# A change to a kernel

A Trainium2 kernel in Tile for eight cores. Each change is traced through the code before it is run; then its result is given, and at the end why.

## The inputs

From the reference program:

~~~python
kernel_name = 'mk_rec_standalone_d1_rec_r8_e3acd2'
_drawn_inputs = setup_float32
def setup_float32(seed: int=0):
    np.random.seed(seed)
    _w = jnp.asarray
    def _rec_inputs():
        import jax
        import jax.numpy as jnp
        _rk = jax.random.key(0)
        r_x0 = -0.000292821 + 1.00034 * jax.random.normal(jax.random.fold_in(_rk, 1), (512, 32, 64), jnp.float32)
        return r_x0
    r_x0 = _rec_inputs()
    def _L0_rec_setup():
        import jax, jax.numpy as jnp
        import numpy as np
        BATCH, FIELD, EMB = (256, 32, 64)
        LAYER_SIZES = [64, 64, 64]
        OUT_DIM = 1
        FINAL_DIM = sum(LAYER_SIZES)
        def _cin_layer(W, b, xk, x0):
            return jnp.einsum('ohm,bhd,bmd->bod', W, xk, x0) + b[None, :, None]
        key = jax.random.key(0)
        ks = jax.random.split(key, 10)
        inp = {'x0': jax.random.normal(ks[0], (BATCH, FIELD, EMB), dtype=jnp.float32), 'W1': jax.random.normal(ks[1], (LAYER_SIZES[0], FIELD, FIELD), dtype=jnp.float32) * 0.05, 'b1': jax.random.normal(ks[2], (LAYER_SIZES[0],), dtype=jnp.float32) * 0.05, 'W2': jax.random.normal(ks[3], (LAYER_SIZES[1], LAYER_SIZES[0], FIELD), dtype=jnp.float32) * 0.05, 'b2': jax.random.normal(ks[4], (LAYER_SIZES[1],), dtype=jnp.float32) * 0.05, 'W3': jax.random.normal(ks[5], (LAYER_SIZES[2], LAYER_SIZES[1], FIELD), dtype=jnp.float32) * 0.05, 'b3': jax.random.normal(ks[6], (LAYER_SIZES[2],), dtype=jnp.float32) * 0.05, 'W_out': jax.random.normal(ks[7], (FINAL_DIM, OUT_DIM), dtype=jnp.float32) * 0.05, 'b_out': jax.random.normal(ks[8], (OUT_DIM,), dtype=jnp.float32) * 0.05}
        return inp
    _L0_rec_all = _L0_rec_setup()
    _L0_rec_in = {k: v for k, v in _L0_rec_all.items() if k in ('W1', 'b1', 'W2', 'b2', 'W3', 'b3', 'W_out', 'b_out')}
    del _L0_rec_all
    return {'r_x0': r_x0, 'L0_rec_W1': _L0_rec_in['W1'], 'L0_rec_b1': _L0_rec_in['b1'], 'L0_rec_W2': _L0_rec_in['W2'], 'L0_rec_b2': _L0_rec_in['b2'], 'L0_rec_W3': _L0_rec_in['W3'], 'L0_rec_b3': _L0_rec_in['b3'], 'L0_rec_W_out': _L0_rec_in['W_out'], 'L0_rec_b_out': _L0_rec_in['b_out']}
def setup_float32(seed=0):
    import zlib
    import numpy as np
    out = dict(_drawn_inputs(seed))
    spreads = {}
    factors = {'L0_rec_b2': 6.441}
    for name, (base, spread) in spreads.items():
        noise = np.random.default_rng([zlib.crc32(name.encode()), seed]).standard_normal(out[name].shape)
        drawn = base * np.exp(spread * noise) if base else spread * noise
        out[name] = jnp.asarray(drawn.astype(out[name].dtype))
    for name, factor in factors.items():
        out[name] = (out[name] * factor).astype(out[name].dtype)
    return out
def setup_inputs():
    return {k: jnp.asarray(v).astype(jnp.bfloat16) for k, v in setup_float32(0).items()}
~~~

## The kernel

This version passes the check below.

~~~python
from concourse import bass, mybir
BF = mybir.dt.bfloat16
F32 = mybir.dt.float32
ALU = mybir.AluOpType
ACTF = mybir.ActivationFunctionType
def input_shard_spec():
    return {"r_x0": (("core_a", "core_b", "hbm"), None, None)}
def kernel(tc, ins, outs):
    nc = tc.nc
    x = ins["r_x0"]
    W1, W2, W3 = ins["L0_rec_W1"], ins["L0_rec_W2"], ins["L0_rec_W3"]
    b1, b2, b3 = ins["L0_rec_b1"], ins["L0_rec_b2"], ins["L0_rec_b3"]
    wo, bo = ins["L0_rec_W_out"], ins["L0_rec_b_out"]
    out = outs[0]
    PE, DVE, ACT, POOL = nc.tensor, nc.vector, nc.scalar, nc.gpsimd
    with (
        tc.sbuf_pool(name="sb", bufs=1) as sb,
        tc.psum_pool(name="pe", bufs=2) as pe,
        tc.psum_pool(name="pm", bufs=4) as pm,
        tc.tile_pool(name="dr", bufs=1, space=bass.MemoryType.DRAM) as dr,
    ):
        X = sb.tile([128, 1024], BF, name="X")
        xv = x[:, :, :].rearrange("(b q) h d -> (q h) b d", q=4)
        Xd = [dr.tile([128, 512], BF, name=f"Xd{c}") for c in range(2)]
        W3s = sb.tile([64, 2048], BF, name="W3s")
        W1s = sb.tile([64, 1024], BF, name="W1s")
        W2x = sb.tile([64, 4096], BF, name="W2x")
        wcol = sb.tile([64, 3], BF, name="wcol")
        bcol = sb.tile([64, 3], BF, name="bcol")
        b2d = sb.tile([128, 1], BF, name="b2d")
        w1d = sb.tile([128, 1], BF, name="w1d")
        boc = sb.tile([64, 1], BF, name="boc")
        XB = sb.tile([128, 4, 1024], BF, name="XB")
        XA = [sb.tile([128, 4, 1024], BF, name=f"XA{t}") for t in range(2)]
        F = [sb.tile([128, 4, 1024], BF, name=f"F{t}") for t in range(4)]
        XX = sb.tile([128, 1024], BF, name="XX")
        cols = [slice(512 * c, 512 * c + 512) for c in range(2)]
        def view(t, rows, off, dims):
            a = t[rows]
            return bass.AP(a.tensor, a.offset + off, [a.ap[0]] + dims)
        I32 = sb.tile([128, 32], BF, name="I32")
        I24 = sb.tile([128, 2, 24], BF, name="I24")
        I2 = sb.tile([128, 64], BF, name="I2")
        I2h = sb.tile([128, 64], BF, name="I2h")
        S64 = sb.tile([128, 64], BF, name="S64")
        I4 = mybir.dt.int32
        D1 = sb.tile([128, 64], I4, name="D1")
        E1 = sb.tile([128, 32], I4, name="E1")
        E2 = sb.tile([128, 64], I4, name="E2")
        E3 = sb.tile([128, 1], I4, name="E3")
        D2 = sb.tile([128, 64], F32, name="D2")
        ge = sb.tile([128, 64], F32, name="ge")
        one1 = sb.tile([128, 1], F32, name="one1")
        mkh = sb.tile([128, 2], BF, name="mkh")
        mk1 = sb.tile([128, 1], F32, name="mk1")
        B2 = sb.tile([128, 2], BF, name="B2")
        BD = sb.tile([128, 2], F32, name="BD")
        mask4 = sb.tile([128, 4], BF, name="mask4")
        c64 = sb.tile([64, 32], F32, name="c64")
        L = sb.tile([128, 256], BF, name="L")
        RA = sb.tile([128, 2, 128], BF, name="RA")
        def load_x(c, eng):
            eng.dma_start(
                out=X[:, cols[c]].rearrange("p (b d) -> p b d", d=64), in_=xv[:, 8 * c : 8 * c + 8, :],
            )
        def load_xb(q, c, eng):
            eng.dma_start(
                out=XB[:, q, cols[c]],
                in_=Xd[c][32 * q + 16 : 32 * q + 32, :].unsqueeze(0).to_broadcast([8, 16, 512]),
            )
        def load_xa(t, q, c, eng):
            eng.dma_start(
                out=XA[t][:, q, cols[c]],
                in_=X[32 * q + 8 * t : 32 * q + 8 * t + 8, cols[c]].unsqueeze(1).to_broadcast([8, 16, 512]),
            )
        SP, AQ = nc.sync, nc.scalar
        order = tc.manual_schedule()
        order.__enter__()
        I32v = I32[:].rearrange("p (f i) -> p f i", f=2)
        ALL = slice(0, 128)
        o64 = slice(0, 64)
        w1v = W1s[:].rearrange("o (i j) -> o i j", j=32)
        w1t = W1s[:].rearrange("o (i j) -> o j i", j=32)
        mine = sb.tile([2, 32], BF, name="mine")
        every = sb.tile([2, 8, 32], BF, name="every")
        warm = sb.tile([128, 512], BF, name="warm")
        LT = sb.tile([128, 2, 128], BF, name="LT")
        AH = sb.tile([128, 4, 64], BF, name="AH")
        AR = sb.tile([128, 4, 64], BF, name="AR")
        GH = sb.tile([64, 512], BF, name="GH")
        GDH = sb.tile([64, 128], BF, name="GDH")
        SH = sb.tile([64, 2, 16, 24], BF, name="SH")
        DH = sb.tile([128, 64], BF, name="DH")
        V3m = sb.tile([128, 32], BF, name="V3m")
        V3s = sb.tile([64, 34], BF, name="V3s")
        V3v = V3s[:].rearrange("o (h k) -> o h k", h=2)
        SW = sb.tile([128, 16, 17], BF, name="SW")
        SWf = SW[:].rearrange("p i j -> p (i j)")
        GO = sb.tile([128, 256], BF, name="GO")
        GOv = GO[:].rearrange("p (a b) -> p a b", a=16)
        GR = sb.tile([128, 2, 4, 16], BF, name="GR")
        SS = sb.tile([128, 16, 24], BF, name="SS")
        GDU = sb.tile([128, 2, 4, 2, 16], BF, name="GDU")
        gduv = GDU[:].rearrange("p z r f c -> p z (r f c)")
        DU = sb.tile([128, 2, 64], BF, name="DU")
        C4 = sb.tile([128, 4], BF, name="C4")
        CB = sb.tile([64, 2], F32, name="CB")
        t1 = sb.tile([64, 1], F32, name="t1")
        t2 = sb.tile([64, 1], F32, name="t2")
        t3 = sb.tile([64, 1], F32, name="t3")
        Hs = [sb.tile([128, 2, 512], BF, name=f"Hs{c}") for c in range(2)]
        P = [sb.tile([128, 2, 512], BF, name=f"P{c}") for c in range(2)]
        load_x(0, SP)
        AQ.dma_start(out=W1s[:], in_=W1[:, :, :].rearrange("o a b -> o (a b)"))
        SP.dma_start(out=Xd[0][:].rearrange("p (b d) -> p b d", d=64), in_=xv[:, 0:8, :])
        AQ.dma_start(out=W3s[:], in_=W3[:, :, :].rearrange("o a b -> o (a b)"))
        SP.dma_start(out=W2x[:, 0:2048], in_=W2[:, :, :].rearrange("o a b -> o (a b)"))
        load_x(1, AQ)
        DVE.memset(warm[:], 0.0)
        for t, step in ((D1, -1), (D2, -2)):
            POOL.iota(
                t[:], pattern=[[step, 64]], base=128, channel_multiplier=1, allow_small_or_imprecise_dtypes=True
            )
        POOL.dma_start(out=wcol[:], in_=wo[:, :].rearrange("(t o) u -> o (t u)", o=64))
        POOL.dma_start(out=bcol[:, 0:1], in_=b1[:].unsqueeze(1))
        cc_cm = tc.collective(replica_groups=[list(range(8))], shared_outs=[every[:]], sems=1)
        cc = cc_cm.__enter__()
        (recv,) = cc.sems
        w_ps = pm.tile([128, 512], F32, name="w_ps", tag="m")
        def fill(n):
            for _ in range(n):
                PE.matmul(w_ps[:], lhsT=warm[:, 0:128], rhs=warm[:], start=True, stop=True)
        fill(5)
        DVE.tensor_scalar(out=E1[:], in0=D1[:, 0:32], scalar1=31, scalar2=None, op0=ALU.bitwise_and)
        DVE.tensor_scalar(out=I32[:], in0=E1[:], scalar1=0.0, scalar2=None, op0=ALU.is_equal)
        DVE.tensor_copy(I24[:, :, 0:16], I32v)
        DVE.tensor_copy(I24[:, :, 16:24], I32v[:, :, 0:8])
        for t in range(2):
            DVE.tensor_tensor(
                out=L[:, 128 * t : 128 * t + 128].rearrange("p (f s i) -> p f s i", f=2, s=4),
                in0=I32v.unsqueeze(2).to_broadcast([128, 2, 4, 16]),
                in1=view(I24, ALL, 4 * t + 1, [[24, 2], [1, 4], [1, 16]]), op=ALU.add,
            )
        DVE.memset(L[:, 248:256], 0.0)
        DVE.tensor_scalar(out=one1[:], in0=D1[:, 0:1], scalar1=248.0, scalar2=None, op0=ALU.is_ge)
        lt_ps = pm.tile([128, 2, 128], F32, name="lt_ps", tag="m")
        for t in range(2):
            PE.matmul(
                lt_ps[:, t, :], lhsT=L[0:32, 128 * t : 128 * t + 128],
                rhs=I32[0:32, :].unsqueeze(1).to_broadcast([32, 4, 32]), start=True, stop=True,
            )
        ACT.mul(LT[:], lt_ps[:], -1.0)
        fill(1)
        DVE.tensor_scalar(out=E2[:], in0=D1[:], scalar1=63, scalar2=None, op0=ALU.bitwise_and)
        DVE.tensor_scalar(out=E3[:], in0=D1[:, 0:1], scalar1=1, scalar2=None, op0=ALU.bitwise_and)
        DVE.tensor_scalar(out=I2[:], in0=E2[:], scalar1=0.0, scalar2=None, op0=ALU.is_equal)
        DVE.tensor_scalar(out=I2h[:], in0=I2[:], scalar1=0.5, scalar2=None, op0=ALU.mult)
        DVE.tensor_copy(
            RA[:].rearrange("p t (a b) -> p (t a) b", b=16), I32[:, 0:16].unsqueeze(2).to_broadcast([128, 16, 16])
        )
        for kh in range(2):
            DVE.tensor_scalar(
                out=mkh[:, kh : kh + 1], in0=E3[:], scalar1=float(kh), scalar2=None, op0=ALU.is_equal
            )
        DVE.tensor_scalar(out=ge[:], in0=D2[:], scalar1=128.0, scalar2=None, op0=ALU.is_ge)
        DVE.scalar_tensor_tensor(out=S64[:], in0=D2[:], scalar=129.0, in1=ge[:], op0=ALU.is_le, op1=ALU.mult)
        def square(c, t, q):
            e = pe.tile([128, 512], F32, name="ea", tag="ea")
            PE.matmul(
                e[:], lhsT=L[32 * q : 32 * q + 32, 128 * (t - 2) : 128 * (t - 2) + 128],
                rhs=X[32 * q : 32 * q + 32, cols[c]], start=True, stop=True,
            )
            if t == 2:
                ACT.activation(F[t][:, q, cols[c]], e[:], ACTF.Square)
            else:
                ACT.activation(F[t][0:121, q, cols[c]], e[0:121, :], ACTF.Square, bias=one1[0:121, :])
        def spread(c, q):
            e = pe.tile([128, 512], F32, name="ed", tag="ed")
            PE.matmul(
                e[:], lhsT=RA[32 * q : 32 * q + 32, 1, :], rhs=X[32 * q : 32 * q + 32, cols[c]],
                start=True, stop=True,
            )
            DVE.tensor_tensor(out=F[1][:, q, cols[c]], in0=e[:], in1=XB[:, q, cols[c]], op=ALU.mult)
        def product(c, t, q):
            DVE.tensor_tensor(
                out=F[t][:, q, cols[c]], in0=XA[t][:, q, cols[c]], in1=XB[:, q, cols[c]], op=ALU.mult
            )
        def xx(c):
            POOL.tensor_tensor(out=XX[:, cols[c]], in0=X[:, cols[c]], in1=X[:, cols[c]], op=ALU.mult)
        accs = {}
        def form_tile(key, c, A, t, first=False, last=False):
            kk = 121 if t == 3 else 128
            if first:
                accs[key] = [pm.tile([128, 512], F32, name="acc", tag="m") for _ in range(2)]
            for q in range(4):
                PE.matmul(
                    accs[key][q // 2][64 * (q % 2) : 64 * (q % 2) + 64, :],
                    lhsT=A[0:kk, t, :], rhs=F[t][0:kk, q, cols[c]], start=first, stop=last,
                )
        def form_small(key, c, wt, src, last=False):
            for q in range(4):
                PE.matmul(
                    accs[key][q // 2][64 * (q % 2) : 64 * (q % 2) + 64, :],
                    lhsT=wt[32 * q : 32 * q + 32, :], rhs=src[32 * q : 32 * q + 32, cols[c]],
                    start=False, stop=last,
                )
        def h_out(c):
            for j in range(2):
                ACT.copy(Hs[c][:, j, :], accs["h", c][j][:])
        def r_out(c):
            for j in range(2):
                DVE.tensor_tensor(out=P[c][:, j, :], in0=accs["r", c][j][:], in1=Hs[c][:, j, :], op=ALU.mult)
        for q in range(4):
            load_xa(0, q, 0, POOL)
        for q in range(4):
            load_xb(q, 0, SP)
        xx(0)
        POOL.dma_start(out=Xd[1][:], in_=X[:, cols[1]])
        for q in range(4):
            load_xa(0, q, 1, SP)
        POOL.dma_start(out=w1d[64:128, :], in_=wo[0:64, :])
        for q in range(4):
            load_xa(1, q, 1, POOL)
        for q in range(4):
            load_xb(q, 1, SP)
        POOL.memset(GDU[:], 0.0)
        POOL.dma_start(out=b2d[:], in_=b2[:].unsqueeze(1).unsqueeze(2).to_broadcast([64, 2, 1]))
        xx(1)
        def sym_off(eng):
            eng.tensor_tensor(
                out=GH[:, 0:256].rearrange("o (a b) -> o a b", a=16),
                in0=w1v[:, 0:16, 16:32], in1=w1t[:, 0:16, 16:32], op=ALU.add,
            )
        sym_off(DVE)
        for j0, n in ((0, 16), (16, 8)):
            DVE.tensor_tensor(
                out=SH[:, :, :, j0 : j0 + n],
                in0=view(W1s, o64, 0, [[16 * 33, 2], [32, 16], [1, n]]),
                in1=view(W1s, o64, 0, [[16 * 33, 2], [1, 16], [32, n]]), op=ALU.add,
            )
        square(0, 2, 0)
        square(0, 2, 1)
        fill(1)
        for f in range(2):
            DVE.tensor_copy(
                GH[:, 256:512].rearrange("o (t f s i) -> o f t s i", t=2, f=2, s=4)[:, f],
                view(SH, o64, 384 * f + 1, [[4, 2], [1, 4], [25, 16]]),
            )
        for f in range(2):
            DVE.memset(GH[:, 384 + 64 * f + 56 : 384 + 64 * f + 64], 0.0)
        DVE.tensor_scalar(out=GH[:, 504:505], in0=bcol[:, 0:1], scalar1=2.0, scalar2=None, op0=ALU.mult)
        DVE.tensor_copy(
            GDH[:].rearrange("o (r i) -> o r i", r=4),
            W1s[:, 0:1024:33].unsqueeze(1).to_broadcast([64, 4, 32]),
        )
        square(0, 2, 2)
        square(0, 2, 3)
        fill(1)
        v3_ps = pm.tile([128, 16], F32, name="v3_ps", tag="m")
        for k0 in range(16):
            PE.matmul(
                v3_ps[:, k0 : k0 + 1], lhsT=W3s[:, k0 : k0 + 127 * 16 + 1 : 16], rhs=wcol[:, 2:3],
                start=True, stop=True,
            )
        DVE.tensor_copy(V3v[:, :, 16:17], wcol[:, 1:2].unsqueeze(1).to_broadcast([64, 2, 1]))
        DVE.tensor_tensor(
            out=V3m[:].rearrange("p (h k) -> p h k", h=2),
            in0=v3_ps[:].unsqueeze(1).to_broadcast([128, 2, 16]),
            in1=mkh[:].unsqueeze(2).to_broadcast([128, 2, 16]), op=ALU.mult,
        )
        square(0, 3, 0)
        square(0, 3, 1)
        fill(2)
        ah_ps = pm.tile([128, 4, 64], F32, name="ah_ps", tag="m")
        for t in range(4):
            PE.matmul(
                ah_ps[:, t, :], lhsT=GH[:, 128 * t : 128 * t + 128],
                rhs=(I2 if t < 2 else I2h)[0:64, :], start=True, stop=True,
            )
        ACT.copy(AH[:], ah_ps[:])
        v3t_ps = pm.tile([64, 32], F32, name="v3t_ps", tag="m")
        PE.matmul(v3t_ps[:], lhsT=S64[:], rhs=V3m[:], start=True, stop=True)
        DVE.tensor_copy(V3v[:, :, 0:16], v3t_ps[:].rearrange("o (h k) -> o h k", h=2))
        DVE.tensor_copy(
            W2x[:, 2048:4096].rearrange("o (h m) -> o h m", m=32)[:, :, 0:16],
            W2x[:, 0:2048].rearrange("o (h m) -> o h m", m=32)[:, :, 16:32],
        )
        square(0, 3, 2)
        square(0, 3, 3)
        fill(2)
        dh_ps = pm.tile([128, 64], F32, name="dh_ps", tag="m")
        PE.matmul(dh_ps[:], lhsT=GDH[:], rhs=I2[0:64, :], start=True, stop=False)
        for t in range(2):
            PE.matmul(dh_ps[:], lhsT=LT[:, t, :], rhs=AH[:, 2 + t, :], start=False, stop=(t == 1))
        product(0, 0, 0)
        DVE.tensor_copy(DH[:], dh_ps[:])
        product(0, 0, 1)
        def fold_mm(j):
            q_ps = pm.tile([128, 8, 34], F32, name=f"q_ps{j}", tag="m")
            for i in range(8):
                m = 8 * j + i
                PE.matmul(q_ps[:, i, :], lhsT=W2x[:, m : m + 127 * 32 + 1 : 32], rhs=V3s[:], start=True, stop=True)
            return q_ps
        def fold_sw(j, q_ps):
            ms = slice(8 * j, 8 * j + 8)
            DVE.tensor_copy(SW[0:64, ms, :], q_ps[0:64, :, 0:17])
            DVE.tensor_copy(SW[64:128, ms, :], q_ps[64:128, :, 17:34])
        def fold_go(j, q_ps):
            ms = slice(8 * j, 8 * j + 8)
            ACT.copy(GOv[0:64, ms, :], q_ps[0:64, :, 17:33])
            ACT.copy(GOv[64:128, :, ms].rearrange("p a b -> p b a"), q_ps[64:128, :, 0:16])
        q0 = fold_mm(0)
        square(1, 2, 0)
        square(1, 2, 1)
        q1 = fold_mm(1)
        fold_go(0, q0)
        fold_sw(0, q0)
        fold_sw(1, q1)
        fold_go(1, q1)
        product(0, 0, 2)
        product(0, 0, 3)
        form_tile(("h", 0), 0, AH, 2, first=True)
        spread(0, 0)
        spread(0, 1)
        form_tile(("h", 0), 0, AH, 3)
        square(1, 2, 2)
        square(1, 2, 3)
        form_small(("h", 0), 0, DH[:], XX)
        spread(0, 2)
        spread(0, 3)
        form_tile(("h", 0), 0, AH, 0)
        square(1, 3, 0)
        square(1, 3, 1)
        for j0, n in ((0, 16), (16, 8)):
            DVE.tensor_tensor(
                out=SS[:, :, j0 : j0 + n], in0=SW[:, :, 0:n],
                in1=SW[:, 0:n, 0:16].rearrange("p i j -> p j i"), op=ALU.add,
            )
        DVE.tensor_copy(GR[:], view(SS, ALL, 1, [[4, 2], [1, 4], [25, 16]]))
        DVE.memset(GR[:, 1, 3, 8:16], 0.0)
        DVE.tensor_scalar(out=GR[64:128, 1, 3, 8:9], in0=w1d[64:128, :], scalar1=2.0, scalar2=None, op0=ALU.mult)
        form_tile(("h", 0), 0, AH, 1, last=True)
        h_out(0)
        square(1, 3, 2)
        square(1, 3, 3)
        for f in range(2):
            ps = slice(64 * f, 64 * f + 64)
            POOL.tensor_copy(GDU[ps, 0, :, f, :], SWf[ps, 0:272:18].unsqueeze(1).to_broadcast([64, 4, 16]))
            POOL.tensor_copy(GDU[ps, 1, :, f, :], SWf[ps, 16:272:17].unsqueeze(1).to_broadcast([64, 4, 16]))
        POOL.dma_start(out=bcol[:, 1:2], in_=b2[:].unsqueeze(1))
        POOL.dma_start(out=bcol[:, 2:3], in_=b3[:].unsqueeze(1))
        POOL.dma_start(out=boc[:], in_=bo[:].unsqueeze(1).to_broadcast([64, 1]))
        ar_ps = pm.tile([128, 2, 64], F32, name="ar_ps", tag="m")
        for t in range(2):
            PE.matmul(ar_ps[:, t, :], lhsT=GO[:, 128 * t : 128 * t + 128], rhs=I2[:], start=True, stop=True)
        ACT.copy(AR[:, 0:2, :], ar_ps[:])
        ar2_ps = pm.tile([128, 2, 64], F32, name="ar2_ps", tag="m")
        for t in range(2):
            for f in range(2):
                ps = slice(64 * f, 64 * f + 64)
                PE.matmul(
                    ar2_ps[ps, t, :], lhsT=GR[ps, t, :, :].rearrange("p s i -> p (s i)"), rhs=I2h[ps, :],
                    start=True, stop=True,
                )
        ACT.copy(AR[:, 2:4, :], ar2_ps[:])
        for q in range(2):
            product(1, 0, q)
        form_tile(("h", 1), 1, AH, 2, first=True)
        du_ps = pe.tile([128, 2, 64], F32, name="du_ps", tag="ed")
        PE.matmul(du_ps[:, 1, :], lhsT=gduv[:, 1, :], rhs=I2[:], start=True, stop=True)
        PE.matmul(du_ps[:, 0, :], lhsT=gduv[:, 0, :], rhs=I2[:], start=True, stop=False)
        for t in range(2):
            PE.matmul(du_ps[:, 0, :], lhsT=LT[:, t, :], rhs=AR[:, 2 + t, :], start=False, stop=(t == 1))
        DVE.tensor_copy(DU[:], du_ps[:])
        form_tile(("h", 1), 1, AH, 3)
        form_small(("h", 1), 1, DH[:], XX)
        c_ps = pe.tile([128, 1], F32, name="c_ps", tag="ed")
        for r in range(4):
            PE.matmul(c_ps[32 * r : 32 * r + 32, :], lhsT=V3m[:], rhs=b2d[:], start=True, stop=True)
        for t in (B2, BD):
            POOL.memset(t[:], 0.0)
            POOL.memset(t[0:64, 0:1], 1.0)
            POOL.memset(t[64:128, 1:2], 1.0)
        POOL.memset(mask4[:], 0.0)
        for q in range(4):
            POOL.memset(mask4[32 * q : 32 * q + 32, q : q + 1], 1.0)
        POOL.memset(c64[:], 64.0)
        POOL.tensor_tensor(out=t1[:], in0=wcol[:, 1:2], in1=bcol[:, 1:2], op=ALU.mult)
        POOL.tensor_tensor(out=t2[:], in0=wcol[:, 2:3], in1=bcol[:, 2:3], op=ALU.mult)
        POOL.tensor_tensor(out=t3[:], in0=t1[:], in1=t2[:], op=ALU.add)
        for q in range(4):
            if q >= 2:
                product(1, 0, q)
        for q in range(4):
            product(1, 1, q)
        def r_forms(c):
            for t in (2, 3):
                form_tile(("r", c), c, AR, t, first=(t == 2))
            form_small(("r", c), c, DU[:, 0, :], XX)
            form_small(("r", c), c, DU[:, 1, :], X)
            form_tile(("r", c), c, AR, 0)
            form_tile(("r", c), c, AR, 1, last=True)
        r_forms(0)
        r_out(0)
        form_tile(("h", 1), 1, AH, 0)
        form_tile(("h", 1), 1, AH, 1, last=True)
        h_out(1)
        DVE.tensor_scalar(out=C4[:], in0=mask4[:], scalar1=c_ps[:], scalar2=None, op0=ALU.mult)
        DVE.scalar_tensor_tensor(
            out=CB[:], in0=boc[:].to_broadcast([64, 2]), scalar=1.0 / 4096.0,
            in1=t3[:].to_broadcast([64, 2]), op0=ALU.mult, op1=ALU.add,
        )
        r_forms(1)
        r_out(1)
        z = pe.tile([128, 8, 4], F32, name="z", tag="ed")
        for cj in range(8):
            PE.matmul(
                z[:, cj, :], lhsT=X[:, 128 * cj : 128 * cj + 128], rhs=C4[:],
                start=(cj == 0), stop=False, skip_group_check=True,
            )
        for c in range(2):
            for j in range(2):
                for k in range(4):
                    PE.matmul(
                        z[:, 4 * c + k, 2 * j : 2 * j + 2], lhsT=P[c][:, j, 128 * k : 128 * k + 128], rhs=B2[:],
                        start=False, stop=True, skip_group_check=True,
                    )
        Zs = sb.tile([128, 32], F32, name="Zs")
        DVE.tensor_copy(Zs[:], z[:].rearrange("p a b -> p (a b)"))
        y_ps = pe.tile([2, 32], F32, name="y_ps", tag="ea")
        PE.matmul(y_ps[:], lhsT=CB[:], rhs=c64[:], start=True, stop=False)
        PE.matmul(y_ps[:], lhsT=BD[:], rhs=Zs[:], start=False, stop=True)
        DVE.tensor_copy(mine[:], y_ps[:])
        cc.remote_dma_broadcast_einops(every[:], mine[:], remote_sem=recv, repeat="R p f -> S p R f")
        cc.wait_inc(recv, 16, acquire=[every[:]])
        cc_cm.__exit__(None, None, None)
        nc.sync.dma_start(
            out=out[:, :].rearrange("(r l q) u -> l r (q u)", l=2, q=4),
            in_=every[:].rearrange("l r (k q) -> l (r k) q", q=4),
        )
        order.__exit__(None, None, None)
~~~

## The check

Each version is built for the chip and then run in the instruction-level simulator with its race detector on. The run must end, and the outputs must be finite and agree with the reference within bounds. A version can fail by a data race, a semaphore race, a deadlock, NaN or inf, wrong values, a read of memory that it has not written, or a refusal by the build. The simulator fills memory that was never written with NaN and refuses most reads of bytes that still belong to an earlier tile. Tile gives a tile its slot at its first write; tiles of one tag take their slots in the order in which the code first writes them, while other ready work may be reordered; a deadlock over slots is found when the kernel is built.

## Change 1, to the kernel above

~~~diff
--- before.py
+++ after.py
@@ -28,7 +28,8 @@
         wcol = sb.tile([64, 3], BF, name="wcol")
         bcol = sb.tile([64, 3], BF, name="bcol")
         b2d = sb.tile([128, 1], BF, name="b2d")
-        w1d = sb.tile([128, 1], BF, name="w1d")
+        bw = sb.tile([128, 2], BF, name="bw")
+        bwf = sb.tile([128, 2], F32, name="bwf")
         boc = sb.tile([64, 1], BF, name="boc")
         XB = sb.tile([128, 4, 1024], BF, name="XB")
         XA = [sb.tile([128, 4, 1024], BF, name=f"XA{t}") for t in range(2)]
@@ -50,7 +51,6 @@
         E3 = sb.tile([128, 1], I4, name="E3")
         D2 = sb.tile([128, 64], F32, name="D2")
         ge = sb.tile([128, 64], F32, name="ge")
-        one1 = sb.tile([128, 1], F32, name="one1")
         mkh = sb.tile([128, 2], BF, name="mkh")
         mk1 = sb.tile([128, 1], F32, name="mk1")
         B2 = sb.tile([128, 2], BF, name="B2")
@@ -111,18 +111,24 @@
         Hs = [sb.tile([128, 2, 512], BF, name=f"Hs{c}") for c in range(2)]
         P = [sb.tile([128, 2, 512], BF, name=f"P{c}") for c in range(2)]
         load_x(0, SP)
-        AQ.dma_start(out=W1s[:], in_=W1[:, :, :].rearrange("o a b -> o (a b)"))
+        SP.dma_start(out=W1s[:], in_=W1[:, :, :].rearrange("o a b -> o (a b)"))
         SP.dma_start(out=Xd[0][:].rearrange("p (b d) -> p b d", d=64), in_=xv[:, 0:8, :])
-        AQ.dma_start(out=W3s[:], in_=W3[:, :, :].rearrange("o a b -> o (a b)"))
+        SP.dma_start(out=W3s[:], in_=W3[:, :, :].rearrange("o a b -> o (a b)"))
         SP.dma_start(out=W2x[:, 0:2048], in_=W2[:, :, :].rearrange("o a b -> o (a b)"))
-        load_x(1, AQ)
-        DVE.memset(warm[:], 0.0)
-        for t, step in ((D1, -1), (D2, -2)):
+        load_x(1, SP)
+        Lz = sb.tile([128, 4, 256], BF, name="Lz")
+        DVE.memset(Lz[:], 0.0)
+        def ramp(t, step):
             POOL.iota(
                 t[:], pattern=[[step, 64]], base=128, channel_multiplier=1, allow_small_or_imprecise_dtypes=True
             )
+        ramp(D1, -1)
+        POOL.memset(warm[:], 0.0)
+        ramp(D2, -2)
         POOL.dma_start(out=wcol[:], in_=wo[:, :].rearrange("(t o) u -> o (t u)", o=64))
-        POOL.dma_start(out=bcol[:, 0:1], in_=b1[:].unsqueeze(1))
+        POOL.dma_start(out=b2d[:], in_=b2[:].unsqueeze(1).unsqueeze(2).to_broadcast([64, 2, 1]))
+        for r in range(2):
+            POOL.dma_start(out=bw[64 * r : 64 * r + 64, 0:1], in_=b1[:].unsqueeze(1))
         cc_cm = tc.collective(replica_groups=[list(range(8))], shared_outs=[every[:]], sems=1)
         cc = cc_cm.__enter__()
         (recv,) = cc.sems
@@ -142,7 +148,8 @@
                 in1=view(I24, ALL, 4 * t + 1, [[24, 2], [1, 4], [1, 16]]), op=ALU.add,
             )
         DVE.memset(L[:, 248:256], 0.0)
-        DVE.tensor_scalar(out=one1[:], in0=D1[:, 0:1], scalar1=248.0, scalar2=None, op0=ALU.is_ge)
+        for q in range(4):
+            (DVE.tensor_copy if q < 2 else ACT.copy)(Lz[32 * q : 32 * q + 32, q, :], L[32 * q : 32 * q + 32, :])
         lt_ps = pm.tile([128, 2, 128], F32, name="lt_ps", tag="m")
         for t in range(2):
             PE.matmul(
@@ -150,7 +157,7 @@
                 rhs=I32[0:32, :].unsqueeze(1).to_broadcast([32, 4, 32]), start=True, stop=True,
             )
         ACT.mul(LT[:], lt_ps[:], -1.0)
-        fill(1)
+        fill(2)
         DVE.tensor_scalar(out=E2[:], in0=D1[:], scalar1=63, scalar2=None, op0=ALU.bitwise_and)
         DVE.tensor_scalar(out=E3[:], in0=D1[:, 0:1], scalar1=1, scalar2=None, op0=ALU.bitwise_and)
         DVE.tensor_scalar(out=I2[:], in0=E2[:], scalar1=0.0, scalar2=None, op0=ALU.is_equal)
@@ -162,18 +169,15 @@
             DVE.tensor_scalar(
                 out=mkh[:, kh : kh + 1], in0=E3[:], scalar1=float(kh), scalar2=None, op0=ALU.is_equal
             )
+        DVE.tensor_copy(bwf[:, 0:1], bw[:, 0:1])
         DVE.tensor_scalar(out=ge[:], in0=D2[:], scalar1=128.0, scalar2=None, op0=ALU.is_ge)
         DVE.scalar_tensor_tensor(out=S64[:], in0=D2[:], scalar=129.0, in1=ge[:], op0=ALU.is_le, op1=ALU.mult)
         def square(c, t, q):
             e = pe.tile([128, 512], F32, name="ea", tag="ea")
             PE.matmul(
-                e[:], lhsT=L[32 * q : 32 * q + 32, 128 * (t - 2) : 128 * (t - 2) + 128],
-                rhs=X[32 * q : 32 * q + 32, cols[c]], start=True, stop=True,
-            )
-            if t == 2:
-                ACT.activation(F[t][:, q, cols[c]], e[:], ACTF.Square)
-            else:
-                ACT.activation(F[t][0:121, q, cols[c]], e[0:121, :], ACTF.Square, bias=one1[0:121, :])
+                e[:], lhsT=Lz[:, q, 128 * (t - 2) : 128 * (t - 2) + 128], rhs=X[:, cols[c]], start=True, stop=True,
+            )
+            ACT.activation(F[t][:, q, cols[c]], e[:], ACTF.Square)
         def spread(c, q):
             e = pe.tile([128, 512], F32, name="ed", tag="ed")
             PE.matmul(
@@ -181,21 +185,20 @@
                 start=True, stop=True,
             )
             DVE.tensor_tensor(out=F[1][:, q, cols[c]], in0=e[:], in1=XB[:, q, cols[c]], op=ALU.mult)
-        def product(c, t, q):
-            DVE.tensor_tensor(
+        def product(c, t, q, eng=DVE):
+            eng.tensor_tensor(
                 out=F[t][:, q, cols[c]], in0=XA[t][:, q, cols[c]], in1=XB[:, q, cols[c]], op=ALU.mult
             )
         def xx(c):
             POOL.tensor_tensor(out=XX[:, cols[c]], in0=X[:, cols[c]], in1=X[:, cols[c]], op=ALU.mult)
         accs = {}
         def form_tile(key, c, A, t, first=False, last=False):
-            kk = 121 if t == 3 else 128
             if first:
                 accs[key] = [pm.tile([128, 512], F32, name="acc", tag="m") for _ in range(2)]
             for q in range(4):
                 PE.matmul(
                     accs[key][q // 2][64 * (q % 2) : 64 * (q % 2) + 64, :],
-                    lhsT=A[0:kk, t, :], rhs=F[t][0:kk, q, cols[c]], start=first, stop=last,
+                    lhsT=A[:, t, :], rhs=F[t][:, q, cols[c]], start=first, stop=last,
                 )
         def form_small(key, c, wt, src, last=False):
             for q in range(4):
@@ -206,10 +209,13 @@
                 )
         def h_out(c):
             for j in range(2):
-                ACT.copy(Hs[c][:, j, :], accs["h", c][j][:])
+                ACT.activation(Hs[c][:, j, :], accs["h", c][j][:], ACTF.Identity, bias=bwf[:, 0:1])
         def r_out(c):
             for j in range(2):
-                DVE.tensor_tensor(out=P[c][:, j, :], in0=accs["r", c][j][:], in1=Hs[c][:, j, :], op=ALU.mult)
+                DVE.scalar_tensor_tensor(
+                    out=P[c][:, j, :], in0=accs["r", c][j][:], scalar=bwf[:, 1:2], in1=Hs[c][:, j, :],
+                    op0=ALU.add, op1=ALU.mult,
+                )
         for q in range(4):
             load_xa(0, q, 0, POOL)
         for q in range(4):
@@ -218,29 +224,27 @@
         POOL.dma_start(out=Xd[1][:], in_=X[:, cols[1]])
         for q in range(4):
             load_xa(0, q, 1, SP)
-        POOL.dma_start(out=w1d[64:128, :], in_=wo[0:64, :])
         for q in range(4):
             load_xa(1, q, 1, POOL)
         for q in range(4):
             load_xb(q, 1, SP)
+        for r in range(2):
+            SP.dma_start(out=bw[64 * r : 64 * r + 64, 1:2], in_=wo[0:64, :])
+        SP.dma_start(out=bcol[:, 1:2], in_=b2[:].unsqueeze(1))
+        SP.dma_start(out=bcol[:, 2:3], in_=b3[:].unsqueeze(1))
+        SP.dma_start(out=boc[:], in_=bo[:].unsqueeze(1).to_broadcast([64, 1]))
         POOL.memset(GDU[:], 0.0)
-        POOL.dma_start(out=b2d[:], in_=b2[:].unsqueeze(1).unsqueeze(2).to_broadcast([64, 2, 1]))
         xx(1)
-        def sym_off(eng):
-            eng.tensor_tensor(
-                out=GH[:, 0:256].rearrange("o (a b) -> o a b", a=16),
-                in0=w1v[:, 0:16, 16:32], in1=w1t[:, 0:16, 16:32], op=ALU.add,
-            )
-        sym_off(DVE)
+        DVE.tensor_tensor(
+            out=GH[:, 0:256].rearrange("o (a b) -> o a b", a=16),
+            in0=w1v[:, 0:16, 16:32], in1=w1t[:, 0:16, 16:32], op=ALU.add,
+        )
         for j0, n in ((0, 16), (16, 8)):
             DVE.tensor_tensor(
                 out=SH[:, :, :, j0 : j0 + n],
                 in0=view(W1s, o64, 0, [[16 * 33, 2], [32, 16], [1, n]]),
                 in1=view(W1s, o64, 0, [[16 * 33, 2], [1, 16], [32, n]]), op=ALU.add,
             )
-        square(0, 2, 0)
-        square(0, 2, 1)
-        fill(1)
         for f in range(2):
             DVE.tensor_copy(
                 GH[:, 256:512].rearrange("o (t f s i) -> o f t s i", t=2, f=2, s=4)[:, f],
@@ -248,53 +252,47 @@
             )
         for f in range(2):
             DVE.memset(GH[:, 384 + 64 * f + 56 : 384 + 64 * f + 64], 0.0)
-        DVE.tensor_scalar(out=GH[:, 504:505], in0=bcol[:, 0:1], scalar1=2.0, scalar2=None, op0=ALU.mult)
         DVE.tensor_copy(
             GDH[:].rearrange("o (r i) -> o r i", r=4),
             W1s[:, 0:1024:33].unsqueeze(1).to_broadcast([64, 4, 32]),
         )
-        square(0, 2, 2)
-        square(0, 2, 3)
-        fill(1)
+        DVE.tensor_copy(V3v[:, :, 16:17], wcol[:, 1:2].unsqueeze(1).to_broadcast([64, 2, 1]))
+        for q in range(4):
+            square(0, 2, q)
         v3_ps = pm.tile([128, 16], F32, name="v3_ps", tag="m")
         for k0 in range(16):
+            if k0 == 8:
+                square(0, 3, 0)
             PE.matmul(
                 v3_ps[:, k0 : k0 + 1], lhsT=W3s[:, k0 : k0 + 127 * 16 + 1 : 16], rhs=wcol[:, 2:3],
                 start=True, stop=True,
             )
-        DVE.tensor_copy(V3v[:, :, 16:17], wcol[:, 1:2].unsqueeze(1).to_broadcast([64, 2, 1]))
         DVE.tensor_tensor(
             out=V3m[:].rearrange("p (h k) -> p h k", h=2),
             in0=v3_ps[:].unsqueeze(1).to_broadcast([128, 2, 16]),
             in1=mkh[:].unsqueeze(2).to_broadcast([128, 2, 16]), op=ALU.mult,
         )
-        square(0, 3, 0)
-        square(0, 3, 1)
-        fill(2)
+        DVE.tensor_copy(
+            W2x[:, 2048:4096].rearrange("o (h m) -> o h m", m=32)[:, :, 0:16],
+            W2x[:, 0:2048].rearrange("o (h m) -> o h m", m=32)[:, :, 16:32],
+        )
         ah_ps = pm.tile([128, 4, 64], F32, name="ah_ps", tag="m")
         for t in range(4):
             PE.matmul(
                 ah_ps[:, t, :], lhsT=GH[:, 128 * t : 128 * t + 128],
                 rhs=(I2 if t < 2 else I2h)[0:64, :], start=True, stop=True,
             )
+        square(0, 3, 1)
         ACT.copy(AH[:], ah_ps[:])
         v3t_ps = pm.tile([64, 32], F32, name="v3t_ps", tag="m")
         PE.matmul(v3t_ps[:], lhsT=S64[:], rhs=V3m[:], start=True, stop=True)
         DVE.tensor_copy(V3v[:, :, 0:16], v3t_ps[:].rearrange("o (h k) -> o h k", h=2))
-        DVE.tensor_copy(
-            W2x[:, 2048:4096].rearrange("o (h m) -> o h m", m=32)[:, :, 0:16],
-            W2x[:, 0:2048].rearrange("o (h m) -> o h m", m=32)[:, :, 16:32],
-        )
         square(0, 3, 2)
-        square(0, 3, 3)
-        fill(2)
         dh_ps = pm.tile([128, 64], F32, name="dh_ps", tag="m")
         PE.matmul(dh_ps[:], lhsT=GDH[:], rhs=I2[0:64, :], start=True, stop=False)
         for t in range(2):
             PE.matmul(dh_ps[:], lhsT=LT[:, t, :], rhs=AH[:, 2 + t, :], start=False, stop=(t == 1))
-        product(0, 0, 0)
-        DVE.tensor_copy(DH[:], dh_ps[:])
-        product(0, 0, 1)
+        square(0, 3, 3)
         def fold_mm(j):
             q_ps = pm.tile([128, 8, 34], F32, name=f"q_ps{j}", tag="m")
             for i in range(8):
@@ -311,50 +309,38 @@
             ACT.copy(GOv[64:128, :, ms].rearrange("p a b -> p b a"), q_ps[64:128, :, 0:16])
         q0 = fold_mm(0)
         square(1, 2, 0)
+        q1 = fold_mm(1)
         square(1, 2, 1)
-        q1 = fold_mm(1)
+        DVE.tensor_copy(DH[:], dh_ps[:])
+        fold_sw(0, q0)
+        product(0, 0, 0)
+        fold_sw(1, q1)
+        for f in range(2):
+            ps = slice(64 * f, 64 * f + 64)
+            POOL.tensor_copy(GDU[ps, 0, :, f, :], SWf[ps, 0:272:18].unsqueeze(1).to_broadcast([64, 4, 16]))
+            POOL.tensor_copy(GDU[ps, 1, :, f, :], SWf[ps, 16:272:17].unsqueeze(1).to_broadcast([64, 4, 16]))
         fold_go(0, q0)
-        fold_sw(0, q0)
-        fold_sw(1, q1)
-        fold_go(1, q1)
-        product(0, 0, 2)
-        product(0, 0, 3)
         form_tile(("h", 0), 0, AH, 2, first=True)
-        spread(0, 0)
-        spread(0, 1)
-        form_tile(("h", 0), 0, AH, 3)
-        square(1, 2, 2)
-        square(1, 2, 3)
-        form_small(("h", 0), 0, DH[:], XX)
-        spread(0, 2)
-        spread(0, 3)
-        form_tile(("h", 0), 0, AH, 0)
-        square(1, 3, 0)
-        square(1, 3, 1)
+        product(0, 0, 1)
         for j0, n in ((0, 16), (16, 8)):
             DVE.tensor_tensor(
                 out=SS[:, :, j0 : j0 + n], in0=SW[:, :, 0:n],
                 in1=SW[:, 0:n, 0:16].rearrange("p i j -> p j i"), op=ALU.add,
             )
+        square(1, 2, 2)
+        fold_go(1, q1)
+        form_tile(("h", 0), 0, AH, 3)
         DVE.tensor_copy(GR[:], view(SS, ALL, 1, [[4, 2], [1, 4], [25, 16]]))
         DVE.memset(GR[:, 1, 3, 8:16], 0.0)
-        DVE.tensor_scalar(out=GR[64:128, 1, 3, 8:9], in0=w1d[64:128, :], scalar1=2.0, scalar2=None, op0=ALU.mult)
-        form_tile(("h", 0), 0, AH, 1, last=True)
-        h_out(0)
-        square(1, 3, 2)
-        square(1, 3, 3)
-        for f in range(2):
-            ps = slice(64 * f, 64 * f + 64)
-            POOL.tensor_copy(GDU[ps, 0, :, f, :], SWf[ps, 0:272:18].unsqueeze(1).to_broadcast([64, 4, 16]))
-            POOL.tensor_copy(GDU[ps, 1, :, f, :], SWf[ps, 16:272:17].unsqueeze(1).to_broadcast([64, 4, 16]))
-        POOL.dma_start(out=bcol[:, 1:2], in_=b2[:].unsqueeze(1))
-        POOL.dma_start(out=bcol[:, 2:3], in_=b3[:].unsqueeze(1))
-        POOL.dma_start(out=boc[:], in_=bo[:].unsqueeze(1).to_broadcast([64, 1]))
-        ar_ps = pm.tile([128, 2, 64], F32, name="ar_ps", tag="m")
+        product(0, 0, 2)
+        product(0, 0, 3)
+        square(1, 2, 3)
+        form_small(("h", 0), 0, DH[:], XX)
+        square(1, 3, 0)
+        ar_ps = pe.tile([128, 2, 64], F32, name="ar_ps", tag="ed")
         for t in range(2):
             PE.matmul(ar_ps[:, t, :], lhsT=GO[:, 128 * t : 128 * t + 128], rhs=I2[:], start=True, stop=True)
-        ACT.copy(AR[:, 0:2, :], ar_ps[:])
-        ar2_ps = pm.tile([128, 2, 64], F32, name="ar2_ps", tag="m")
+        ar2_ps = pe.tile([128, 2, 64], F32, name="ar2_ps", tag="ed")
         for t in range(2):
             for f in range(2):
                 ps = slice(64 * f, 64 * f + 64)
@@ -362,18 +348,32 @@
                     ar2_ps[ps, t, :], lhsT=GR[ps, t, :, :].rearrange("p s i -> p (s i)"), rhs=I2h[ps, :],
                     start=True, stop=True,
                 )
+        ACT.copy(AR[:, 0:2, :], ar_ps[:])
         ACT.copy(AR[:, 2:4, :], ar2_ps[:])
-        for q in range(2):
-            product(1, 0, q)
-        form_tile(("h", 1), 1, AH, 2, first=True)
+        spread(0, 0)
+        spread(0, 1)
+        form_tile(("h", 0), 0, AH, 0)
+        square(1, 3, 1)
+        spread(0, 2)
+        spread(0, 3)
+        square(1, 3, 2)
+        form_tile(("h", 0), 0, AH, 1, last=True)
+        h_out(0)
+        square(1, 3, 3)
+        for t in (2, 3):
+            form_tile(("r", 0), 0, AR, t, first=(t == 2))
         du_ps = pe.tile([128, 2, 64], F32, name="du_ps", tag="ed")
         PE.matmul(du_ps[:, 1, :], lhsT=gduv[:, 1, :], rhs=I2[:], start=True, stop=True)
         PE.matmul(du_ps[:, 0, :], lhsT=gduv[:, 0, :], rhs=I2[:], start=True, stop=False)
         for t in range(2):
             PE.matmul(du_ps[:, 0, :], lhsT=LT[:, t, :], rhs=AR[:, 2 + t, :], start=False, stop=(t == 1))
         DVE.tensor_copy(DU[:], du_ps[:])
-        form_tile(("h", 1), 1, AH, 3)
-        form_small(("h", 1), 1, DH[:], XX)
+        for t in (0, 1):
+            form_tile(("r", 0), 0, AR, t)
+        form_small(("r", 0), 0, DU[:, 1, :], X)
+        form_small(("r", 0), 0, DU[:, 0, :], XX, last=True)
+        for q in range(4):
+            product(1, 0, q)
         c_ps = pe.tile([128, 1], F32, name="c_ps", tag="ed")
         for r in range(4):
             PE.matmul(c_ps[32 * r : 32 * r + 32, :], lhsT=V3m[:], rhs=b2d[:], start=True, stop=True)
@@ -385,32 +385,32 @@
         for q in range(4):
             POOL.memset(mask4[32 * q : 32 * q + 32, q : q + 1], 1.0)
         POOL.memset(c64[:], 64.0)
+        product(1, 1, 1, POOL)
+        product(1, 1, 3, POOL)
         POOL.tensor_tensor(out=t1[:], in0=wcol[:, 1:2], in1=bcol[:, 1:2], op=ALU.mult)
         POOL.tensor_tensor(out=t2[:], in0=wcol[:, 2:3], in1=bcol[:, 2:3], op=ALU.mult)
         POOL.tensor_tensor(out=t3[:], in0=t1[:], in1=t2[:], op=ALU.add)
-        for q in range(4):
-            if q >= 2:
-                product(1, 0, q)
-        for q in range(4):
-            product(1, 1, q)
-        def r_forms(c):
-            for t in (2, 3):
-                form_tile(("r", c), c, AR, t, first=(t == 2))
-            form_small(("r", c), c, DU[:, 0, :], XX)
-            form_small(("r", c), c, DU[:, 1, :], X)
-            form_tile(("r", c), c, AR, 0)
-            form_tile(("r", c), c, AR, 1, last=True)
-        r_forms(0)
+        form_tile(("h", 1), 1, AH, 2, first=True)
+        form_tile(("h", 1), 1, AH, 3)
+        form_small(("h", 1), 1, DH[:], XX)
+        product(1, 1, 0)
+        product(1, 1, 2)
+        DVE.tensor_copy(bwf[:, 1:2], bw[:, 1:2])
         r_out(0)
         form_tile(("h", 1), 1, AH, 0)
         form_tile(("h", 1), 1, AH, 1, last=True)
         h_out(1)
+        for t in (2, 3):
+            form_tile(("r", 1), 1, AR, t, first=(t == 2))
+        form_small(("r", 1), 1, DU[:, 1, :], X)
+        form_small(("r", 1), 1, DU[:, 0, :], XX)
+        for t in (0, 1):
+            form_tile(("r", 1), 1, AR, t, last=(t == 1))
         DVE.tensor_scalar(out=C4[:], in0=mask4[:], scalar1=c_ps[:], scalar2=None, op0=ALU.mult)
         DVE.scalar_tensor_tensor(
             out=CB[:], in0=boc[:].to_broadcast([64, 2]), scalar=1.0 / 4096.0,
             in1=t3[:].to_broadcast([64, 2]), op0=ALU.mult, op1=ALU.add,
         )
-        r_forms(1)
         r_out(1)
         z = pe.tile([128, 8, 4], F32, name="z", tag="ed")
         for cj in range(8):
~~~

### Trace

1. The diff, hunk by hunk.
   - Tiles: `w1d` and `one1` go; `bw` (bf16) and `bwf` (F32), both [128,2], and `Lz` [128,4,256] bf16 arrive.
   - Loads: the W1, W3 and X half 1 loads move from AQ to SP. The `warm` memset moves to POOL. `b2d` loads earlier, and `bw[:,0:1]` takes b1 twice.
   - `Lz` is zeroed and four diagonal blocks are copied in from `L`.
   - `square` contracts 128 rows through `Lz` and has no bias; `form_tile` drops `kk`.
   - `h_out` adds `bwf[:,0:1]`; `r_out` adds `bwf[:,1:2]` and then multiplies.
   - The `bcol[:,1:3]`, `boc` and `bw[:,1:2]` loads go to SP. The writes of `GH[:,504:505]` and `GR[64:128,1,3,8:9]` go.
   - Fills, squares, products, folds and forms are reordered. `ar_ps` and `ar2_ps` move from tag "m" to tag "ed". Two products go to POOL.

2. Removed names. `one1` was read only in `square`, and `w1d` only in the GR row; both readers are gone. `bcol[:,0:1]` is no longer written. Its only reader, `GH[:,504:505]`, is gone too, and the remaining reads are `bcol[:,1:2]` and `bcol[:,2:3]`, loaded on SP. `AQ` is still defined. No dangling read is left.

3. Writers of `Lz`. `DVE.memset(Lz[:], 0.0)` covers all 1024 columns. Then q=0 and 1 (DVE) and q=2 and 3 (ACT) copy `L[32*q : 32*q + 32, :]` into the same partitions of slot q, after `DVE.memset(L[:, 248:256], 0.0)`. Start partitions are 0, 32, 64, 96 on both sides. For q=2, t=3 the matmul reads `Lz[:, 2, 128:256]`, nonzero only on rows 64–95, against all 128 rows of X. Could an X row be unwritten? `load_x` fills 128 partitions (4 × 32) for 512 columns in each half. The zero rows multiply finite values, so the product equals the old K=32 result.

4. The lost bias row. Formerly `one1` was 1 where 128+p ≥ 248, so p ≥ 120, which made F[3] row 120 equal to 1. Column 504 of GH, 2·b1, times the 0.5 of `I2h` gave b1.
   Now L columns 248–255 are zero, so F[3] rows 120–127 are 0² = 0. `ACT.activation(F[t][:, q, cols[c]], e[:], ACTF.Square)` writes all 128 rows, so `rhs=F[t][:, q, cols[c]]` reads nothing unwritten. GH columns 504–511 are zeroed by the f=1 memset (384+64+56 = 504), so AH is finite there. b1 returns in `h_out`.
   Does the DH correction change? `LT` rows 120–127 of t=1 come from zero L columns, so the old b1 row contributed zero there. DH is unchanged.

5. The R side. `GR[:, 1, 3, 8:16]` is zeroed for both f halves, so AR rows 120–127 of t=3 are zero. The old term was 2·w1·0.5 = w1 for each o. `bw[64r:64r+64, 1:2]` holds `wo[0:64]` for r=0 and 1, and the accumulators put o on partitions 64·(q%2)+o. Each partition therefore gets its own w1. The result is (R+w1)·(H+b1), the same value as before.

6. Operand legality and the writers of `bwf`. The Identity activation takes a [128,1] F32 bias, which the Trainium skill's ScalarE page allows as a pointer operand, and a PSUM input. In `r_out`, `in0` is PSUM, `in1` is SBUF bf16, and the scalar is [128,1] F32 in SBUF; only one tensor input is in PSUM. All start at partition 0.
   `bwf[:,0:1]` is copied before `square` is defined, far before `h_out(0)`. `bwf[:,1:2]` is copied just before `r_out(0)`, after its SP loads in the text. Both columns exist at first read.

7. Slots of tag "m" (4 buffers). First writes run: w, lt, v3, ah, v3t, dh, q0, q1, h0 pair, r0 pair, h1 pair, r1 pair.
   - v3t needs w: its last use is `fill(2)`, before v3.
   - dh needs lt, read by `ACT.mul`. q0 needs v3, read by V3m. q1 needs ah, read by the AH copy.
   - The h0 pair needs v3t and dh. The V3v copy and `DVE.tensor_copy(DH[:], dh_ps[:])` both precede `form_tile(("h", 0), 0, AH, 2, first=True)`.
   - The r0 pair needs q0 and q1. `fold_sw` and `fold_go(1, q1)` come earlier.
   - The h1 pair needs the h0 pair: `h_out(0)` is earlier. The r1 pair needs the r0 pair: `r_out(0)` is earlier.
   
   Every release precedes the claim in program order, so no cycle forms.

8. Slots of tag "ed" (2 buffers). The order is ar, ar2, spread 0 to 3, du, c, z. `spread(0, 0)` needs ar freed: both AR copies are written before it, and ACT reaches them after `square(1, 3, 0)`, whose matmul precedes ar on PE. du and c follow spreads 2 and 3. z needs du, freed by the DU copy. c stays live until C4, which precedes z. Tag "ea" carries squares and then `y_ps`, each square read by the next ACT line. Two "ea", two "ed" and four "m" banks make eight, as before.

9. Data order of the forms. For h0: F2 by squares (0,2,*), F3 by (0,3,*), F0 by four products, F1 by four spreads, all before tiles 2, 3, 0 and 1 respectively. For r0, DU is copied before both `form_small` calls, and XX and X half 0 are ready.
   For h1: squares (1,2,*) and (1,3,*) end before its first tile. F0 comes from `product(1, 0, q)`. F1 comes from q=1 and 3 on POOL and q=0 and 2 on DVE, all before `form_tile(("h", 1), 1, AH, 1, last=True)`. XA[1] half 1 is loaded for all four q. POOL operands there are SBUF only.

10. Accumulation flags. Each q writes its own 64 partitions, with `start` only on t=2, so no clear reaches another open group. r0 ends with `last=True` on the DU0/XX small; h0, h1 and r1 end on tile 1. In `v3_ps`, `square(0, 3, 0)` falls between k0=7 and 8 but writes another tile's bank, and the v3 columns each open and close alone. du is unchanged: column block 1 closes before block 0 starts.

11. Could the moved folds race? GDU copies on POOL read `SWf` after both `fold_sw` calls, over the earlier GDU memset. Partitions match, so each core rereads only what it wrote. `fold_sw` (DVE) and `fold_go` (ACT) touch one bank, and Tile orders same-bank pairs of two engines. GO is complete before ar, and GR before ar2.

12. Queue moves. SP now issues the W1, W2 and W3 loads, then `load_xb(q, 1, SP)`, which waits for the `Xd[1]` copy on POOL. That copy needs only X half 1, loaded earlier by SP, so no wait points forward. The collective and its `recv` wait are untouched. Growth is about 2 KiB per partition.

13. Weighing. No fault survived. The riskiest new accesses are the full 128-row reads of F[3] and the reuse of "ed" for ar/ar2. The first closes on the full-height Square write, the second on the AR copies placed before `spread(0, 0)`. The bias algebra is exact up to rounding. The forecast is a pass.

Verdict before the run: it passes the check (chance of passing: 93 in 100).

### Result

The version passed the check.

## Why change 1 passed

A near version read memory that it had not written, or went out of bounds:

~~~text
concourse.bass_interp.WorkerFailure: Worker process crashed during simulation: 1 (exit code 1), 2 (exit code 1), 3 (exit code 1), 4 (exit code 1), 5 (exit code 1), 6 (exit code 1), 7 (exit code 1), 8 (exit code 1)
Worker 1 raised RuntimeError: Attempt to read data for sbuf tensor SW_158 (id: 54) accessed memory that's uninitialized
(The other workers' errors are in this exception's `raised`, and on stderr.)
~~~

From that version to this one:

~~~diff
--- before.py
+++ after.py
@@ -236,8 +236,4 @@
         POOL.memset(GDU[:], 0.0)
         xx(1)
-        for f in range(2):
-            ps = slice(64 * f, 64 * f + 64)
-            POOL.tensor_copy(GDU[ps, 0, :, f, :], SWf[ps, 0:272:18].unsqueeze(1).to_broadcast([64, 4, 16]))
-            POOL.tensor_copy(GDU[ps, 1, :, f, :], SWf[ps, 16:272:17].unsqueeze(1).to_broadcast([64, 4, 16]))
         DVE.tensor_tensor(
             out=GH[:, 0:256].rearrange("o (a b) -> o a b", a=16),
@@ -320,4 +316,8 @@
         product(0, 0, 0)
         fold_sw(1, q1)
+        for f in range(2):
+            ps = slice(64 * f, 64 * f + 64)
+            POOL.tensor_copy(GDU[ps, 0, :, f, :], SWf[ps, 0:272:18].unsqueeze(1).to_broadcast([64, 4, 16]))
+            POOL.tensor_copy(GDU[ps, 1, :, f, :], SWf[ps, 16:272:17].unsqueeze(1).to_broadcast([64, 4, 16]))
         fold_go(0, q0)
         form_tile(("h", 0), 0, AH, 2, first=True)
~~~

The change could most easily have broken at the four POOL copies into `GDU`, whose sources are `SWf[ps, 0:272:18]` and `SWf[ps, 16:272:17]`. `SWf` is only a view of `SW`, and `SW` has one writer, `fold_sw`: `DVE.tensor_copy(SW[0:64, ms, :], q_ps[0:64, :, 0:17])` and its twin for rows 64 to 128. The strided reads take sixteen elements each, spread over all sixteen blocks of 17, so both `fold_sw(0, q0)` and `fold_sw(1, q1)` must come first. In this version the loop stands directly after `fold_sw(1, q1)`.

The near version has the same four copies directly after `xx(1)`, before either fold is written in the program. Its message names the tensor: "sbuf tensor SW_158 ... accessed memory that's uninitialized". The moved loop is the only difference between the two. A dependency comes from accesses traced earlier, so a read written before its producer gets no wait on it; that follows from the language's tracking of read-after-write in program order and from the message. The earlier `POOL.memset(GDU[:], 0.0)` fills the destination, not this source.

The trace in hindsight. Step 11 decided it: it places the `GDU` copies after both `fold_sw` calls, which is the exact difference from the near version. It rested the ordering of `fold_sw` and `fold_go` on Tile's same-bank rule, which holds.

Step 6 says "both columns exist at first read", and the result settles that. It settles too the doubts of steps 7 and 8 over slots: the build found no deadlock.

Step 12's "Growth is about 2 KiB per partition" recounts correctly: `Lz` is 4 × 256 × 2 = 2048 bytes. Step 7's slot order also recounts correctly.

One reason in step 11 is false: "each core rereads only what it wrote". The four copies read `SW`, which DVE wrote, and only overwrite `GDU`. The f=1 copies also start at partition 64 while the memset starts at 0, so with the Q7 cores counted from an operand's start partition a different core serves those rows. The run passed its race detector all the same; the other steps hold.

To carry over. When a block that reads an on-chip tile through a view is moved up or down, find every writer of the underlying tile and check that each stands earlier in the program than the read, over the whole strided range.
